# A change to a kernel

A Trainium2 kernel in raw Bass. Each change is traced through the code before it is run; then its result is given, and at the end why.

## The inputs

From the reference program:

~~~python
kernel_name = 'mk_conv_attn_hybrid_d4_conv_nchw256_r2_aa7cbd'
~~~

The reference program's inputs, by name, type and shape:

~~~text
x: float32 [4, 128, 32, 32]
L0_conv_gn_gamma: float32 [128]
L0_conv_gn_beta: float32 [128]
L0_conv_qkv_w: float32 [384, 128]
L0_conv_qkv_b: float32 [384]
L0_conv_proj_w: float32 [128, 128]
L0_conv_proj_b: float32 [128]
L1_conv_w_out: float32 [128, 128]
L1_conv_b_out: float32 [128]
L2_attn_w_qkv: float32 [128, 768]
L2_attn_w_out: float32 [256, 128]
L2_attn_b_out: float32 [128]
L2_ffn_Wr: float32 [128, 8]
L2_ffn_br: float32 [8]
L2_ffn_W1: float32 [8, 128, 128]
L2_ffn_b1: float32 [8, 128]
L2_ffn_g1: float32 [8, 128]
L2_ffn_be1: float32 [8, 128]
L2_ffn_m1: float32 [8, 128]
L2_ffn_v1: float32 [8, 128]
L2_ffn_W2: float32 [8, 128, 128]
L2_ffn_b2: float32 [8, 128]
L2_ffn_g2: float32 [8, 128]
L2_ffn_be2: float32 [8, 128]
L2_ffn_m2: float32 [8, 128]
L2_ffn_v2: float32 [8, 128]
L2_ffn_Wo: float32 [8, 128, 128]
L2_ffn_bo: float32 [8, 128]
L3_attn_g_in_w: float32 [384, 128]
L3_attn_g_in_b: float32 [384]
L3_attn_g_out_w: float32 [128, 128]
L3_attn_g_out_b: float32 [128]
L3_attn_t_in_w: float32 [384, 128]
L3_attn_t_in_b: float32 [384]
L3_attn_t_out_w: float32 [128, 128]
L3_attn_t_out_b: float32 [128]
L3_attn_fus_w1: float32 [256, 256]
L3_attn_fus_b1: float32 [256]
L3_attn_fus_w2: float32 [128, 256]
L3_attn_fus_b2: float32 [128]
L3_attn_ffn_w1: float32 [256, 128]
L3_attn_ffn_b1: float32 [256]
L3_attn_ffn_w2: float32 [128, 256]
L3_attn_ffn_b2: float32 [128]
L3_attn_gn_g: float32 [128]
L3_attn_gn_b: float32 [128]
L3_attn_fn_g: float32 [128]
L3_attn_fn_b: float32 [128]
L3_ffn_W_gat: float32 [128, 16]
L3_ffn_att_src: float32 [4, 4]
L3_ffn_att_dst: float32 [4, 4]
L3_ffn_b_gat: float32 [16]
L3_ffn_ln_gamma: float32 [16]
L3_ffn_ln_beta: float32 [16]
L3_ffn_W1: float32 [4, 128, 256]
L3_ffn_b1: float32 [4, 256]
L3_ffn_W2: float32 [4, 256, 128]
L3_ffn_b2: float32 [4, 128]
L3_ffn_edge_index: int32 [2, 524288]
~~~

## The kernel

This version passes the check below. Parts that the changes do not touch are left out, as marked.

~~~python
import itertools
from contextlib import ExitStack, contextmanager
import concourse.bass as bass
from concourse import mybir
F32 = mybir.dt.float32
BF16 = mybir.dt.bfloat16
I32 = mybir.dt.int32
ALU = mybir.AluOpType
ACT = mybir.ActivationFunctionType
AX = mybir.AxisListType
P = 128
B, IMG = 4, 32
N = IMG * IMG
NT = N // P
M = B * N
MT = M // P
BANK = 512
NC2 = N // BANK
ROW = 32
E1, E2 = 8, 4
# ... lines 21 to 24 left out
SERIAL = itertools.count()
# ... lines 26 to 29 left out
        sems = [c.enter_context(nc.semaphore(f"{n}_{next(SERIAL)}")) for n in names]
# ... lines 31 to 47 left out
        nc.all_engine_barrier(sem_only=True)
    nc.all_engine_barrier(sem_only=True)
def sbuf(nc, name, shape, dt):
    return nc.sbuf_tensor(f"{name}_{next(SERIAL)}", shape, dt)
def psum(nc, name, shape, dt):
    return nc.psum_tensor(f"{name}_{next(SERIAL)}", shape, dt)
# ... lines 54 to 61 left out
    def __init__(self, engine, sem):
        self.engine, self.sem, self.count = engine, sem, 0
    def add(self, instruction):
        instruction.then_inc(self.sem, 1)
        self.count += 1
# ... lines 67 to 72 left out
    def __init__(self, sem, each):
        self.sem, self.each = sem, each
    def wait(self, engine, b, count=None):
        engine.wait_ge(self.sem, b * self.each + (self.each if count is None else count))
class Bank:
    def __init__(self, psum, ready, off):
        self.psum, self.ready, self.off = psum, ready, off
# ... lines 80 to 92 left out
    def __init__(self, *programs):
        self.programs = [[start, start, program] for start, program in programs]
# ... lines 95 to 102 left out
def affine(nc, on_act, out, in_, scale=1.0, bias=0.0, func=ACT.Identity):
    if on_act:
        return nc.scalar.activation(out, in_, func, bias=bias, scale=scale)
    return nc.vector.tensor_scalar(out, in_, scale, bias, ALU.mult, ALU.add)
def product_pass(nc, ps, n, product, evacuate, by="ad"):
# ... lines 108 to 119 left out
        def _(act):
            for i in share["a"]:
                act.wait_ge(ready, i + 1)
                evacuate(True, i, ps[:, i % ring]).then_inc(by_act, 1)
        @block.vector
        def _(dve):
            for i in share["d"]:
                dve.wait_ge(ready, i + 1)
                evacuate(False, i, ps[:, i % ring]).then_inc(by_dve, 1)
def turn_tiles(nc, ps, ident, pairs, combine=None):
    def product(i, bank):
        for k, tile in enumerate(pairs[i][0]):
            last = nc.tensor.transpose(bank[0:tile.shape[1], k * P:(k + 1) * P], tile, ident[:])
        return last
# ... lines 134 to 144 left out
        link(nc.gpsimd.affine_select(out=out, in_=out, compare_op=compare, fill=fill, base=base,
                                     pattern=pattern, channel_multiplier=1))
# ... lines 147 to 155 left out
        link(nc.gpsimd.affine_select(out=view, in_=view, compare_op=ALU.is_ge, fill=0.0,
                                     base=size - 1, pattern=high, channel_multiplier=-1))
# ... lines 158 to 170 left out
        for part in range(3):
# ... lines 172 to 186 left out
C_G_IN = C_MOE + 80
C_G_OUT, C_T_IN, C_T_OUT, C_FUS1, C_FFN1, C_B1 = C_G_IN + 3, C_G_IN + 4, C_G_IN + 7, C_G_IN + 8, C_G_IN + 10, C_G_IN + 12
# ... lines 189 to 194 left out
        ps = c.enter_context(psum(nc, "ps_w", [P, 8, BANK], F32))
        rows = [(C_GN_G, w["L0_conv_gn_gamma"]), (C_GN_B, w["L0_conv_gn_beta"]), (C_QKV_B, w["L0_conv_qkv_b"]),
                (C_PROJ_B, w["L0_conv_proj_b"]), (C_L1_B, w["L1_conv_b_out"])]
# ... lines 198 to 233 left out
            def _(pool):
                nc.gpsimd.memset(table[:], 0.0).then_inc(cleared, 1)
                make_constants(nc, k, linker(pool, made))
            @block.sync
            def _(sp):
                for out, in_ in straight:
                    sp.dma_start(out, in_).then_inc(loaded, 16)
                sp.wait_ge(loaded, 16 * (len(straight) + len(sources) + n_row_loads))
# ... lines 242 to 260 left out
            def _(act):
                for j in range(2):
                    v = C_MOE + E1 * (4 + 5 * j)
                    nc.scalar.activation(k.bn[:, j, 0, :], k.cols[:, v:v + E1], ACT.Sqrt,
                                         bias=k.eps[:, 1:2]).then_inc(scaled, 1)
# ... lines 266 to 293 left out
        ps = c.enter_context(psum(nc, "gn_ps", [P, BANK], F32))
        block, chained, ready, averaged, rooted = c.enter_context(stage(nc, "chained", "moments", "averaged", "rooted"))
# ... lines 296 to 318 left out
        def _(pe):
            pe.wait_ge(ready, 1)
            nc.tensor.matmul(ps[:, 0:2], mean_matrix[:], s[:, 0:2], start=True, stop=True).then_inc(averaged, 1)
        @block.scalar
        def _(act):
            act.wait_ge(ready, 2)
            nc.scalar.activation(s[:, 6:7], s[:, 5:6], ACT.Sqrt, bias=k.eps[:, 0:1]).then_inc(rooted, 1)
def layer_norm(nc, k, x, out, gamma=None, beta=None, ps=None, turned=None):
    with ExitStack() as c:
        stats = c.enter_context(sbuf(nc, "ln_stats", [P, NT, 6], F32))
        s = c.enter_context(sbuf(nc, "ln_s", [P, NT, 2], F32))
        block, chained, collected, ready, rooted, normed, half_ready, turned_ready, off = c.enter_context(stage(
            nc, "chained", "collected", "variance", "rooted", "normed", "half_ready", "turned_ready", "off"))
        HALF = NT // 2
# ... lines 333 to 375 left out
STACK = 96
WIDTH = {16: 32, 32: 64}
VISIT = {16: 2, 32: 2}
# ... lines 379 to 412 left out
        def _(sp):
            for j in range(2):
                sp.wait_ge(split, j + 1)
                sp.dma_start(k.parts_dram[j].rearrange("s p n -> p s n"), parts[:, j]).then_inc(k.parted, 16)
# ... lines 417 to 419 left out
        for r, part in enumerate(blocks[j]):
# ... lines 421 to 427 left out
        def _(sp):
            start_stacks(sp, k, hd, 0)
        @block.scalar
        def _(act):
            start_stacks(act, k, hd, 1)
def dense_attention(nc, k, hd, o_cm, bias, w_out, finish, beside=None):
# ... lines 434 to 439 left out
    steps = [(g * share + j, m) for g in range(groups) for m in range(NT) for j in range(share)]
# ... lines 441 to 463 left out
    RING = 3
# ... lines 465 to 611 left out
            def carry_off(g):
                dve.wait_ge(mixed_ready, (ends[g] + 1) // visit)
                for n in range(NC2):
                    nc.vector.tensor_copy(rows_of_group(den, g, n),
                                          O[width * n + 32:width * (n + 1), :]).then_inc(off_by_dve, 1)
# ... lines 617 to 646 left out
            def _(pool):
                beside.split(pool, edges_loaded, edges_linked, edges_coded)
            @block.sync
            def _(sp):
                beside.load(sp, edges_loaded)
                beside.store(sp, edges_folded, edges_stored)
# ... lines 653 to 665 left out
    nc.all_engine_barrier(sem_only=True)
SPREAD = 5
def local_attention(nc, k, K, H, q, shifted_k, shifted_v, place, spread, w_out, out, mask=None, mirrored=False,
# ... lines 669 to 675 left out
    GR = SPREAD * H
    HALF = NT // 2
# ... lines 678 to 683 left out
        parts = c.enter_context(sbuf(nc, "loc_parts", [P, NT, groups, 3 * GR], BF16))
# ... lines 685 to 701 left out
            def half(x, u):
                return x[:, HALF * u:HALF * (u + 1)]
            def grouped(u):
                return half(att, u).rearrange("p t (g r) -> p (t g) r", r=GR)
            def part(i, u):
                return half(parts, u)[:, :, :, i * GR:(i + 1) * GR].rearrange("p t g r -> p (t g) r")
# ... lines 708 to 737 left out
                def _(pool):
                    nc.gpsimd.memset(padded[:], 0.0).then_inc(zeroed, 1)
# ... lines 740 to 860 left out
                def _(sp):
                    start_stacks(sp, k, next_stacks, 0)
                @block.scalar
                def _(act):
                    start_stacks(act, k, next_stacks, 1)
# ... lines 866 to 893 left out
def chunk(a, n, size=BANK):
    return a[:, n * size:(n + 1) * size]
def turn_image(nc, k, ps, x, out, combine=None):
    pairs = [([x[:, t, :] if len(x.shape) == 3 else chunk(x, t, P) for t in range(u, u + 4)],
              out[:, u:u + 4, :] if len(out.shape) == 3 else
              chunk(out, u // 4).rearrange("p (k n) -> p k n", n=P)) for u in range(0, NT, 4)]
    turn_tiles(nc, ps, k.ident, pairs, combine)
# ... lines 901 to 903 left out
        def _(act):
            for out, in_ in pairs[1::2]:
                nc.scalar.copy(out, in_).then_inc(by_act, 1)
        @block.vector
        def _(dve):
            for out, in_ in pairs[0::2]:
                nc.vector.tensor_copy(out, in_).then_inc(by_dve, 1)
# ... lines 911 to 923 left out
            def _(pool):
                nc.gpsimd.memset(k.stacks[STACK:STACK + 3, 1, 0:3], 1.0).then_inc(made, 1)
            @block.vector
            def _(dve):
                nc.vector.memset(k.stacks[STACK:STACK + 3, 1, 3:8], 1.0).then_inc(made, 1)
                nc.vector.memset(k.v_ext[:], 1.0).then_inc(made, 1)
# ... lines 930 to 935 left out
            def _(dve):
                nc.vector.memset(buffer[:], 0.0).then_inc(cleared, 1)
# ... lines 938 to 942 left out
        parts = c.enter_context(sbuf(nc, "l0_parts", [P, 2, 3, N], BF16))
# ... lines 944 to 957 left out
        ps = c.enter_context(psum(nc, "l0_ps", [P, 7, BANK], F32))
# ... lines 959 to 961 left out
def finish_attention(nc, k, b, x, edge_index):
    with ExitStack() as c:
        o_cm = c.enter_context(sbuf(nc, "l0_o", [P, N], F32))
        dense_attention(nc, k, 32, o_cm, k.cols[:, C_QKV_B + 2:C_QKV_B + 3], k.turned[:, 3, :],
# ... lines 966 to 968 left out
                        beside=EdgeSplit(nc, k, c, edge_index, b))
def local_attention_of_image(nc, k, b, x, pad):
    with ExitStack() as c:
        def sb(name, shape):
            return c.enter_context(sbuf(nc, name, shape, F32))
        group_norm(nc, k, x[:], pad[:, 2:2 + IMG, 2:2 + IMG], k.mean4, None, None)
        rows = BANK // IMG
# ... lines 976 to 978 left out
        def out(n, acc):
            return nc.vector.scalar_tensor_tensor(chunk(x, n), acc, k.cols[:, C_L1_B:C_L1_B + 1], chunk(x, n),
                                                  ALU.add, ALU.add)
# ... lines 982 to 987 left out
def linear_attention(nc, k, b):
    with ExitStack() as c:
        def sb(name, shape):
            return c.enter_context(sbuf(nc, name, shape, F32))
        G = 16
        t_tm, xn, xc = k.t_tm[:, b], sb("l2_xn", [P, NT, P]), sb("l2_xc", [P, N])
        kv, sq = sb("l2_kv", [P, NT, 4 * P]), sb("l2_sq", [P, NT, 4 * P])
        st = sb("l2_st", [P, NT, G])
        dots, mo, g = sb("l2_dots", [P, 2, P]), sb("l2_mo", [P, 2, P]), sb("l2_g", [P, P])
        ps = c.enter_context(psum(nc, "l2_ps", [P, 8, BANK], F32))
# ... lines 998 to 1054 left out
def mixture_weights(nc, k):
    with ExitStack() as c:
        feat = c.enter_context(sbuf(nc, "mw_feat", [P, N], F32))
        s = c.enter_context(sbuf(nc, "mw_s", [P, 2, NT], F32))
        ps = c.enter_context(psum(nc, "mw_ps", [P, 8, BANK], F32))
# ... lines 1060 to 1067 left out
        def product(i, bank):
# ... lines 1069 to 1075 left out
        with stage(nc, "chained", "exped") as (block, chained, exped):
            @block.vector
            def _(dve):
# ... lines 1079 to 1082 left out
                dve.wait_ge(exped, 1)
                link(nc.vector.tensor_reduce(s[:, 1], k.mix[:], AX.X, ALU.add))
                link(nc.vector.reciprocal(s[:, 1], s[:, 1]))
                link(nc.vector.tensor_tensor(k.mix[:], k.mix[:], s[:, 1].unsqueeze(2).broadcast_to([P, NT, E1]),
                                             ALU.mult))
            @block.scalar
            def _(act):
                act.wait_ge(chained, 2)
# ... lines 1091 to 1188 stand in the diff
    IN_GROUP = SHARE * NT
    STEPS = HEADS * NT
    VISIT, PROBS = 2, 4
    RING, HALVES = 2, 3
# ... lines 1193 to 1195 left out
    TURNS = 2 * STEPS
# ... lines 1197 to 1202 left out
    def __init__(self, nc, k, c):
        self.nc, self.k = nc, k
        def sb(name, shape, dt=F32):
            return c.enter_context(sbuf(nc, name, shape, dt))
# ... lines 1207 to 1217 left out
        self.parts, self.qk = sb("f_parts", [P, 3, N], BF16), sb("f_qk", [P, 2, N])
        self.lq, self.pads = sb("f_lq", [P, N]), sb("f_pads", [P, 2, N + 4])
        self.prod = sb("f_prod", [P, 2, N])
        self.rows, self.weighed = self.prod[0:self.ROWS, 0, :], self.prod[:].rearrange("p s (n q) -> p (s n) q", q=BANK)
# ... lines 1222 to 1224 left out
        self.hid, self.bent, self.straight = sb("f_hid", [P, 2, N]), sb("f_bent", [P, BANK]), sb("f_straight", [P, BANK])
        self.x2 = sb("f_x2", [P, NT, P])
# ... lines 1227 to 1261 left out
            def _(pe):
                nc.tensor.matmul(ps[:, 0:1], k.turned[:, k.t_g_out, :], k.cols[:, C_G_IN + 2:C_G_IN + 3], start=True,
                                 stop=True).then_inc(carried, 1)
        nc.all_engine_barrier(sem_only=True)
# ... lines 1266 to 1268 left out
        nc.all_engine_barrier(sem_only=True)
def fourth_layer_stream(nc, k, f, c):
    HD, HEADS, SHARE, GROUPS, IN_GROUP = f.HD, f.HEADS, f.SHARE, f.GROUPS, f.IN_GROUP
    STEPS, VISIT, PROBS, RING, HALVES, TURNS = f.STEPS, f.VISIT, f.PROBS, f.RING, f.HALVES, f.TURNS
    steps = [(b * HEADS + g * SHARE + j, m) for b in range(B) for g in range(GROUPS) for m in range(NT)
# ... lines 1274 to 1311 left out
    def semaphore(name):
        sem = c.enter_context(nc.semaphore(f"{name}_{next(SERIAL)}"))
        f.semaphores.append(sem.num)
        return sem
# ... lines 1316 to 1324 left out
    weighed, added = signal("weighed", 10), signal("added", 8)
# ... lines 1326 to 1330 left out
    dve_pre, dve_local, dve_tail, pool_pre, pool_tail = (
        semaphore(n) for n in ("dve_pre", "dve_local", "dve_tail", "pool_pre", "pool_tail"))
    x0 = Bank(side[:, 0], x0_ready, x0_off)
    x1 = Bank(side[:, 1], x1_ready, x1_off)
# ... lines 1335 to 1520 left out
        before, beside = starts(pre, local, tail)
# ... lines 1522 to 1656 left out
        def carry_off(group):
            act.wait_ge(mixed_ready, (last_step(group) + 1) // VISIT)
            if group >= 2:
                act.wait_ge(moved[group % 2], 16 * f.MOVES * (group // 2))
            nc.scalar.copy(f.raw[:, group % 2], O[:]).then_inc(o_off, 1)
        before, beside = starts(pre, local, tail)
# ... lines 1663 to 1684 left out
    def _(dve):
        link = linker(dve, parts_made)
# ... lines 1687 to 1709 left out
        def local(b):
            K, H = f.WINDOW, f.LOCAL_HEADS
# ... lines 1712 to 1791 left out
        before, beside = starts(pre, local, tail)
# ... lines 1793 to 1803 left out
    def _(pool):
# ... lines 1805 to 1844 left out
        def tail(b):
            xr, t_tm = f.xn[:, b % 3], k.t_tm[:, b]
# ... lines 1847 to 1873 left out
        before, beside = starts(pre, local, tail)
# ... lines 1875 to 1877 left out
    def _(sp):
        def pre(b):
            for j in range(2):
                yield 24 if j == 0 else 36
                split.wait(sp, b, j + 1)
                if b >= 2:
                    for loaded in stacked:
                        sp.wait_ge(loaded, 16 * f.LOADS * (b - 1))
                sp.dma_start(f.parts_dram[b % 2, j].rearrange("s p n -> p s n"), f.parts[:]).then_inc(parted.sem, 16)
# ... lines 1887 to 1889 left out
        def tail(b):
# ... lines 1891 to 1900 left out
            for h in range(HEADS):
                sp.dma_start(f.share_of[HD * h:HD * (h + 1), :],
                             f.inverse_dram[h].partition_broadcast(HD)).then_inc(share_in.sem, 16)
# ... lines 1904 to 1930 left out
        before, beside = starts(pre, local, tail)
# ... lines 1932 to 1934 left out
        for s in range(len(steps)):
# ... lines 1936 to 1940 left out
                    load_stacks(group + GROUPS)
            for n in range(NC2):
# ... lines 1943 to 1969 stand in the diff
BAND = MT // BANDS
SLOTS = 32
ALL = BANDS * SLOTS
FEAT = GH + GH * GE + GH
PIECE = EW // B
CLASSES = 8
# ... lines 1976 to 1981 left out
BY_CLASS, BY_OWNER = CLASSES * LIST, 16 * LIST
# ... lines 1983 to 2005 left out
class EdgeSplit:
    def __init__(self, nc, k, c, edge_index, i):
# ... lines 2008 to 2012 left out
        def sb(name, shape, dt=F32):
            return c.enter_context(sbuf(nc, name, shape, dt))
        self.raw = sb("es_raw", [P, 2, PIECE], I32)
        self.last, self.rest, self.t = sb("es_last", [P, PIECE]), sb("es_rest", [P, PIECE]), sb("es_t", [P, PIECE // 2])
        self.columns, self.candidates = sb("es_columns", [P, LAST_COLUMNS]), sb("es_candidates", [P, REST_COLUMNS])
        self.scratch, self.count = sb("es_scratch", [P, PIECE]), sb("es_count", [P, 2])
    def load(self, sp, loaded):
        for s in range(2):
            sp.dma_start(self.raw[:, s], self.ends[s]).then_inc(loaded, 16)
    def split(self, pool, loaded, linked, coded):
        nc, src, dst, last, rest = self.nc, self.raw[:, 0], self.raw[:, 1], self.last, self.rest
        link = linker(pool, linked)
        pool.wait_ge(loaded, 32)
# ... lines 2026 to 2033 left out
    def steps(self, dve, chained, coded, folded):
        nc, k = self.nc, self.k
        link = linker(dve, chained)
        dve.wait_ge(coded, 1)
        at = 0
# ... lines 2039 to 2042 left out
        at = 0
# ... lines 2044 to 2058 left out
    def store(self, sp, folded, stored):
# ... lines 2060 to 2070 left out
class FirstLists:
    def __init__(self, nc, k, c, r):
        self.nc, self.k, self.r = nc, k, r
        def sb(name, shape, dt=F32):
            return c.enter_context(sbuf(nc, name, shape, dt))
        self.columns, self.whole = sb("fl_columns", [P, B * LAST_COLUMNS]), sb("fl_whole", [P, 2, B * LAST_COLUMNS], I32)
        self.digits = sb("fl_digits", [P, 2, B * LAST_COLUMNS], BF16)
        self.x, self.list, self.scratch = sb("fl_x", [P, CANDIDATES]), sb("fl_list", [P, LIST]), sb("fl_s", [P, CANDIDATES])
    def load(self, sp, loaded):
        sp.dma_start(self.x[:], self.k.candidates_dram).then_inc(loaded, 16)
        sp.dma_start(self.columns[:], self.k.last_dram).then_inc(loaded, 16)
    def steps(self, dve, link, loaded, listed, left):
# ... lines 2083 to 2101 left out
    def store(self, sp, listed, left, stored):
# ... lines 2103 to 2112 left out
class ClassLists:
    def __init__(self, nc, k, c, r):
        self.nc, self.k = nc, k
        self.x, self.list, self.scratch = (c.enter_context(sbuf(nc, n, [P, w], F32)) for n, w in (
            ("cl_x", BY_CLASS), ("cl_list", LIST), ("cl_scratch", BY_CLASS)))
    def load(self, sp, loaded):
        for c in range(CLASSES):
            sp.dma_start(self.x[16 * c:16 * c + 16, :], spread_to_classes(self.k.lists[0], c)).then_inc(loaded, 16)
    def steps(self, dve, link, loaded, listed, left):
# ... lines 2122 to 2137 left out
    def store(self, sp, listed, left, stored):
        sp.wait_ge(listed, 1)
        sp.dma_start(self.k.lists[1], self.list[:]).then_inc(stored, 16)
        sp.wait_ge(left, 1)
        sp.dma_start(self.k.left_dram[:, LEFT_BY_CLASS:LEFT_BY_OWNER], self.x[:]).then_inc(stored, 16)
        sp.wait_ge(stored, 32)
OWNER_ROUNDS = 7
class OwnerLists:
    def __init__(self, nc, k, c, r):
        self.nc, self.k, self.r = nc, k, r
    def load(self, sp, loaded):
        for c in range(CLASSES):
            sp.dma_start(self.r.by_owner[16 * c:16 * c + 16, :], spread_to_owners(self.k.lists[1], c)).then_inc(loaded, 16)
    def steps(self, dve, link, loaded, listed, left):
        nc, k, x, found = self.nc, self.k, self.r.by_owner[:], self.r.found
# ... lines 2153 to 2160 left out
    def store(self, sp, listed, left, stored):
        pass
class OwnedSlots:
    def __init__(self, nc, k, c, r):
        self.nc, self.k, self.r = nc, k, r
        def sb(name, shape, dt=F32):
            return c.enter_context(sbuf(nc, name, shape, dt))
        self.scratch, self.banded = sb("os_scratch", [P, BY_OWNER]), sb("os_banded", [P, BANDS, LIST])
        self.code, self.f, self.whole = sb("os_code", [P, ALL]), sb("os_f", [P, 2, ALL]), sb("os_whole", [P, 2, ALL], I32)
    def load(self, sp, loaded):
        pass
    def steps(self, dve, link, loaded, listed, left):
        nc, k, x, found, banded = self.nc, self.k, self.r.by_owner[:], self.r.found, self.banded
# ... lines 2174 to 2180 left out
        nc.vector.tensor_copy(self.scratch[:, 0:1], found[:, 0:1]).then_inc(left, 1)
# ... lines 2182 to 2187 left out
        dve.wait_ge(left, 1)
        count_left(nc, k, link, banded[:].rearrange("p g n -> p (g n)"), self.scratch[:, 0:BANDS * LIST])
        nc.vector.tensor_copy(self.scratch[:, 0:1], found[:, 0:1]).then_inc(left, 1)
        yield
        dve.wait_ge(left, 2)
        decode(nc, k, link, self.code, self.f, self.whole, k.slot_from, k.slot_tile)
    def store(self, sp, listed, left, stored):
        sp.wait_ge(left, 1)
        sp.dma_start(self.k.left_dram[:, LEFT_BY_OWNER:LEFT_BANDED], self.r.by_owner[:]).then_inc(stored, 16)
        sp.wait_ge(left, 2)
        sp.dma_start(self.k.left_dram[:, LEFT_BANDED:LEFT], self.banded[:].rearrange("p g n -> p (g n)")).then_inc(stored, 16)
        sp.wait_ge(stored, 32)
# ... lines 2200 to 2213 left out
def count_laps(nc, k, link):
    rows, stored = k.laps[:, 0:1], k.laps[:, 1:2]
    link(nc.vector.tensor_scalar(k.laps[:, 2:3], rows, 1.0, 32.0, ALU.min, ALU.mult))
    link(nc.vector.tensor_scalar(k.laps[:, 3:4], rows, 4.0, 1.0, ALU.mult, ALU.add))
    link(nc.vector.tensor_tensor(rows, k.laps[:, 2:3], k.laps[:, 3:4], ALU.add))
    link(nc.vector.tensor_scalar(stored, stored, 1.0, float(WINDOWS - 1), ALU.min, ALU.mult))
    link(nc.vector.tensor_scalar(stored, stored, 1.0, None, ALU.add))
# ... lines 2221 to 2234 stand in the diff
        def _(pool):
            nc.gpsimd.iota(whole[:, 0:1], [[0, 1]], base=0, channel_multiplier=OWNED).then_inc(made, 1)
            nc.gpsimd.iota(k.tiles[:], [[1, MT]], base=1, channel_multiplier=0,
                           allow_small_or_imprecise_dtypes=True).then_inc(made, 1)
# ... lines 2239 to 2256 left out
    link(nc.vector.tensor_scalar(scratch, candidates, low, None, ALU.is_gt, ALU.add, accum_out=out))
# ... lines 2258 to 2262 left out
class Taking:
    def __init__(self, nc, k, e, c):
        self.nc, self.k, self.e = nc, k, e
        def sb(name, shape, dt=F32):
            return c.enter_context(sbuf(nc, name, shape, dt))
# ... lines 2268 to 2284 left out
    def exponents(self, act, g, shifted, exped):
        act.wait_ge(shifted, g + 1)
        self.nc.scalar.activation(self.n[:, 1], self.n[:, 1], ACT.Exp).then_inc(exped, 1)
        self.nc.scalar.activation(self.p[:], self.z[:], ACT.Exp).then_inc(exped, 1)
    def band(self, dve, link, g, packed, shifted, exped, banded):
# ... lines 2290 to 2297 left out
        best, change, total, part, own = (n[:, i] for i in range(5))
# ... lines 2299 to 2333 left out
class Refill:
    def __init__(self, nc, k, c, window):
        self.nc, self.k = nc, k
        def sb(name, shape, dt=F32):
            return c.enter_context(sbuf(nc, name, shape, dt))
# ... lines 2339 to 2344 left out
    def load(self, sp, loaded):
        for here, there in self.places:
            sp.dma_start(here, there).then_inc(loaded, 16)
    def store(self, sp, drawn, stored, spread):
# ... lines 2349 to 2379 left out
def take_in_slots(nc, k, e, window):
    with ExitStack() as c:
        def sb(name, shape, dt=F32):
            return c.enter_context(sbuf(nc, name, shape, dt))
# ... lines 2384 to 2388 left out
        rows, last_row = sb("ts_rows", [P, MT, FEAT]), sb("ts_last", [P, FEAT])
        n = sb("ts_n", [P, 3, GH, MT])
        ps = c.enter_context(psum(nc, "ts_ps", [P, 2, BANK], F32))
# ... lines 2392 to 2405 left out
        def _(pool):
            t.gather(pool, gathered)
# ... lines 2408 to 2485 left out
def choose_experts(nc, k, e):
    with ExitStack() as c:
        def sb(name, shape):
            return c.enter_context(sbuf(nc, name, shape, F32))
# ... lines 2490 to 2499 stand in the diff
            link(nc.vector.tensor_tensor(both[:, 2], k.shift[:], e.shift[:], ALU.max))
            link(nc.vector.tensor_tensor(both[:, 0], k.shift[:], both[:, 2], ALU.subtract))
            nc.vector.tensor_tensor(both[:, 1], e.shift[:], both[:, 2], ALU.subtract).then_inc(final, 1)
            dve.wait_ge(exped, 1)
            for den, num, part in ((k.den, k.num, both[:, 0]), (e.den, e.num, both[:, 1])):
# ... lines 2505 to 2521 left out
            nc.vector.tensor_reduce(st[:, 1], sq[:], AX.X, ALU.add).then_inc(final, 1)
            dve.wait_ge(rooted, 1)
# ... lines 2524 to 2539 left out
            nc.vector.tensor_tensor(s[:], s[:], st[:, 3].unsqueeze(1).broadcast_to([P, GE, MT]), ALU.subtract).then_inc(final, 1)
            dve.wait_ge(exped, 2)
# ... lines 2542 to 2544 left out
            nc.vector.tensor_tensor(s[:], s[:], st[:, 4].unsqueeze(1).broadcast_to([P, GE, MT]), ALU.mult).then_inc(chosen, 1)
        @block.sync
        def _(sp):
# ... lines 2548 to 2562 stand in the diff
            nc.scalar.activation(both[:, 0:2], both[:, 0:2], ACT.Exp).then_inc(exped, 1)
            act.wait_ge(final, 2)
# ... lines 2565 to 2572 stand in the diff
    with stage(nc) as (block,):
        @block.sync
        def _(sp):
            sp.dma_start(k.x1[:], w["L3_ffn_W1"].rearrange("e d h -> d e h")).then_inc(k.late, 16)
            sp.dma_start(k.x2[:], w["L3_ffn_W2"].rearrange("e (s h) d -> h e s d", h=P)).then_inc(k.late, 16)
            sp.dma_start(k.x2_b[:], w["L3_ffn_b2"]).then_inc(k.late, 16)
    e = Edges()
    e.shift, e.den, e.a_dst = (sb(f"own_{n}", [P, GH, MT]) for n in ("shift", "den", "a_dst"))
    e.num = sb("own_num", [P, GE, GH, MT])
    laps = nc.values_load(k.laps_int[0:1, 0:1], min_val=0, max_val=8 * EDGES)
    windows = nc.values_load(k.laps_int[0:1, 1:2], min_val=0, max_val=WINDOWS)
    nc.all_engine_barrier(sem_only=True)
# ... lines 2585 to 2601 stand in the diff
    with ExitStack() as c:
        def sb(name, shape, dt=F32):
            return c.enter_context(sbuf(nc, name, shape, dt))
        k = Kept()
        k.xn_cm = sb("xn_cm", [P, B, N])
        k.x_cm = k.xn_cm
        k.t_tm = sb("t_tm", [P, B, NT, P])
        k.left, k.bounds, k.band_low, k.tiles = (sb(n, [P, w]) for n, w in (
            ("left", 3), ("bounds", 4), ("band_low", BANDS + 1), ("tiles", MT)))
# ... lines 2611 to 2614 left out
        k.ident, k.place32 = sb("ident", [P, P]), sb("place32", [P, 9 * 4])
# ... lines 2616 to 2620 left out
        k.cols, k.qb, k.bn = sb("cols", [P, P]), sb("qb", [P, 8]), sb("bn", [P, 2, 2, E1])
        k.ident_b = sb("ident_b", [P, P], BF16)
# ... lines 2623 to 2628 stand in the diff
        k.rows, k.wide = sb("rows", [1, 2, P]), sb("wide", [P, 6, P])
        k.last_dram = nc.dram_tensor("last_columns", [P, B * LAST_COLUMNS], F32).ap()
        k.candidates_dram = nc.dram_tensor("candidates", [P, CANDIDATES], F32).ap()
        k.left_dram = nc.dram_tensor("left_codes", [P, LEFT], F32).ap()
        k.digits_dram = nc.dram_tensor("last_digits", [P, 2, B * LAST_COLUMNS], BF16).ap()
# ... lines 2634 to 2639 stand in the diff
                return c2.enter_context(sbuf(nc, name, shape, F32))
            k.mean16, k.mean4, k.block32 = (sb2(n, [P, P]) for n in ("mean16", "mean4", "block32"))
            k.place16 = sb2("place16", [P, 25 * 8])
            k.spread16 = c2.enter_context(sbuf(nc, "spread16", [120, SPREAD * P], BF16))
            k.w_kv, k.w_o2 = sb2("w_kv", [P, 4 * P]), sb2("w_o2", [P, 2, P])
            k.m1, k.m2, k.mo = (sb2(n, [P, E1, P]) for n in ("m1", "m2", "mo"))
            k.mo_b, k.wr, k.mix, k.mix_t = sb2("mo_b", [E1, P]), sb2("wr", [P, E1]), sb2("mix", [P, NT, E1]), sb2("mix_t", [E1, N])
            load_weights(nc, k, w)
            make_bounds(nc, k)
            first_layers(nc, k, w["L3_ffn_edge_index"])
# ... lines 2650 to 2662 stand in the diff
L1_conv_b_out L2_attn_w_qkv L2_attn_w_out L2_attn_b_out L2_ffn_Wr L2_ffn_br L2_ffn_W1 L2_ffn_b1 L2_ffn_g1 L2_ffn_be1
L2_ffn_m1 L2_ffn_v1 L2_ffn_W2 L2_ffn_b2 L2_ffn_g2 L2_ffn_be2 L2_ffn_m2 L2_ffn_v2 L2_ffn_Wo L2_ffn_bo L3_attn_g_in_w
# ... lines 2665 to 2679 left out
~~~

## The check

Each version is built for the chip and then run in the instruction-level simulator with its race detector on. The run must end, and the outputs must be finite and agree with the reference within bounds. A version can fail by a data race, a semaphore race, a deadlock, NaN or inf, wrong values, a read of memory that it has not written, or a refusal by the build. The simulator fills memory that was never written with NaN and refuses most reads of bytes that still belong to an earlier tile.

## Change 1, to the kernel above

~~~diff
--- before.py
+++ after.py
@@ -1091,98 +1091,104 @@
                 nc.scalar.activation(k.mix[:], k.mix[:], ACT.Exp).then_inc(exped, 1)
         turn_tiles(nc, ps, k.ident, [([k.mix[:, t] for t in range(u, u + 4)],
                                       k.mix_t[:, u * P:(u + 4) * P].rearrange("p (k n) -> p k n", n=P)) for u in (0, 4)])
-def mixture(nc, k, xc, t_tm, weight, weight_t, experts, bias, hidden, out_parts, beside=None):
+def batch_normed_mixtures(nc, k):
     with ExitStack() as c:
-        ps = c.enter_context(psum(nc, "mx_ps", [P, 8, BANK], F32))
-        def bias_product(i, bank):
-            for t in range(4):
-                last = nc.tensor.matmul(bank[:, t * P:(t + 1) * P], chunk(weight_t, 4 * i + t, P), bias, start=True,
-                                        stop=True)
-            return last
-        product_pass(nc, ps, 2, bias_product, lambda on_act, i, bank: nc.vector.tensor_tensor(
-            t_tm[:, 4 * i:4 * i + 4].rearrange("p t n -> p (t n)"), bank,
-            t_tm[:, 4 * i:4 * i + 4].rearrange("p t n -> p (t n)"), ALU.add), by="d")
-        n_h = hidden.n
-        block, hidden_ready, hidden_off, out_ready, added, loaded, chained, listed, left, stored = c.enter_context(
-            stage(nc, "hidden_ready", "hidden_off", "out_ready", "added", "loaded", "chained", "listed", "left", "stored"))
-        RING = 6
+        def sb(name, shape, dt=F32):
+            return c.enter_context(sbuf(nc, name, shape, dt))
+        r = Routing()
+        r.by_owner, r.found = sb("by_owner", [P, BY_OWNER]), sb("found", [P, LIST])
+        parts = [part(nc, k, c, r) for part in (FirstLists, ClassLists, OwnerLists, OwnedSlots)]
+        mix, h1, h2 = sb("bm_mix", [P, E1, N]), sb("bm_h1", [P, N]), sb("bm_h2", [P, 2, N])
+        ps = c.enter_context(psum(nc, "bm_ps", [P, 8, BANK], F32))
+        (block, hidden_ready, hidden_off, weighed, out_ready, added, mix_out, chained, *sems) = c.enter_context(
+            stage(nc, "hidden_ready", "hidden_off", "weighed", "out_ready", "added", "mix_out", "chained",
+                  *(f"mix_in_{e}" for e in range(E1)), *(f"{n}_{i}" for i in range(len(parts)) for n in ("loaded", "listed", "left", "stored"))))
+        mix_in, of_part = sems[:E1], [sems[E1 + 4 * i:E1 + 4 * i + 4] for i in range(len(parts))]
+        HIDDEN, runs = 4, B * E1
+        def out_bank(b, u):
+            return ps[:, HIDDEN + 2 * (b % 2) + u]
+        def half(x, u):
+            return chunk(h2[:, x % 2], u)
         @block.tensor
         def _(pe):
-            for e in range(experts + 1):
-                if e < experts:
-                    for i in range(n_h):
-                        g = e * n_h + i
-                        if g >= RING:
-                            pe.wait_ge(hidden_off, g - RING + 1)
-                        need = hidden.needs(i)
-                        if need is not None:
-                            pe.wait_ge(hidden_off, e * n_h + need + 1)
-                        hidden.product(e, i, ps[:, g % RING]).then_inc(hidden_ready, 1)
-                if e >= 1:
-                    for u in range(2):
-                        o = 2 * (e - 1) + u
-                        pe.wait_ge(hidden_off, e * n_h)
-                        if o >= 2:
-                            pe.wait_ge(added, 4 * (o - 1))
-                        for t in range(4):
-                            parts = out_parts(e - 1, 4 * u + t)
-                            for j, (lhs, rhs) in enumerate(parts):
-                                last = nc.tensor.matmul(ps[:, 6 + u, t * P:(t + 1) * P], lhs, rhs, start=(j == 0),
-                                                        stop=(j == len(parts) - 1))
-                        last.then_inc(out_ready, 1)
+            def hidden(x, i):
+                b, e = divmod(x, E1)
+                g = 4 * x + i
+                if g >= HIDDEN:
+                    pe.wait_ge(hidden_off, g - HIDDEN + 1)
+                if i < 2:
+                    w1, inner = k.m1[:, e], chunk(k.xn_cm[:, b], i)
+                else:
+                    pe.wait_ge(hidden_off, 4 * x + i - 1)
+                    w1, inner = k.m2[:, e], chunk(h1, i - 2)
+                nc.tensor.matmul(ps[:, g % HIDDEN], w1, inner, start=True, stop=True).then_inc(hidden_ready, 1)
+            def out(x, u):
+                b, e = divmod(x, E1)
+                bank = out_bank(b, u)
+                if e == 0:
+                    if b >= 2:
+                        pe.wait_ge(added, 2 * (b - 2) + u + 1)
+                    for t in range(4):
+                        nc.tensor.matmul(bank[:, t * P:(t + 1) * P], chunk(k.mix_t, 4 * u + t, P), k.mo_b[:],
+                                         start=(t == 0), stop=False)
+                pe.wait_ge(weighed, 2 * x + u + 1)
+                for t in range(4):
+                    last = nc.tensor.matmul(bank[:, t * P:(t + 1) * P], chunk(half(x, u), t, P), k.mo[:, e], start=False,
+                                            stop=(e == E1 - 1 and t == 3))
+                if e == E1 - 1:
+                    last.then_inc(out_ready, 1)
+            for x in range(runs + 1):
+                for u in range(2):
+                    if x < runs:
+                        hidden(x, 2 * u)
+                        hidden(x, 2 * u + 1)
+                    if x >= 1:
+                        out(x - 1, u)
         @block.scalar
         def _(act):
-            for e in range(experts):
-                for i in range(n_h):
-                    g = e * n_h + i
-                    if i == 0 and e >= 2:
-                        act.wait_ge(out_ready, 2 * (e - 1))
-                    act.wait_ge(hidden_ready, g + 1)
-                    hidden.evacuate(e, i, ps[:, g % RING]).then_inc(hidden_off, 1)
-        if beside is not None:
-            @block.sync
-            def _(sp):
-                beside.load(sp, loaded)
-                beside.store(sp, listed, left, stored)
+            for x in range(runs):
+                e = x % E1
+                for i in range(4):
+                    j, n = divmod(i, 2)
+                    act.wait_ge(hidden_ready, 4 * x + i + 1)
+                    nc.scalar.activation(chunk(h1, n) if j == 0 else half(x, n), ps[:, (4 * x + i) % HIDDEN], ACT.Relu,
+                                         bias=k.bn[:, j, 1, e:e + 1], scale=k.bn[:, j, 0, e:e + 1]).then_inc(hidden_off, 1)
+        @block.sync
+        def _(sp):
+            sp.dma_start(k.mix_dram, k.mix_t[:]).then_inc(mix_out, 16)
+            parts[0].load(sp, of_part[0][0])
+            sp.wait_ge(mix_out, 16)
+            for e in range(E1):
+                sp.dma_start(mix[:, e], k.mix_dram[e].partition_broadcast(P)).then_inc(mix_in[e], 16)
+            for i, (part, (loaded, listed, left, stored)) in enumerate(zip(parts, of_part)):
+                if i >= 1:
+                    part.load(sp, loaded)
+                part.store(sp, listed, left, stored)
         @block.vector
         def _(dve):
-            if beside is not None:
-                beside_steps = beside.steps(dve, linker(dve, chained), loaded, listed, left)
-            for e in range(experts):
+            link = linker(dve, chained)
+            def lists():
+                for part, (loaded, listed, left, stored) in zip(parts, of_part):
+                    yield from part.steps(dve, link, loaded, listed, left)
+            def add(b, u):
+                rows = k.t_tm[:, b, 4 * u:4 * u + 4].rearrange("p t n -> p (t n)")
+                dve.wait_ge(out_ready, 2 * b + u + 1)
+                nc.vector.tensor_tensor(rows, out_bank(b, u), rows, ALU.add).then_inc(added, 1)
+            steps = lists()
+            for x in range(runs):
+                b, e = divmod(x, E1)
                 for u in range(2):
-                    if beside is not None:
-                        next(beside_steps, None)
-                    dve.wait_ge(out_ready, 2 * e + u + 1)
-                    for t in range(4):
-                        tt = 4 * u + t
-                        if e >= 1:
-                            dve.wait_ge(added, 8 * (e - 1) + tt + 1)
-                        nc.vector.scalar_tensor_tensor(t_tm[:, tt], ps[:, 6 + u, t * P:(t + 1) * P],
-                                                       weight[:, tt, e:e + 1], t_tm[:, tt], ALU.mult,
-                                                       ALU.add).then_inc(added, 1)
-            if beside is not None:
-                for _ in beside_steps:
-                    pass
-class Hidden:
-    def __init__(self, n, needs, product, evacuate):
-        self.n, self.needs, self.product, self.evacuate = n, needs, product, evacuate
-def batch_normed_mixture(nc, k, b, beside):
-    with ExitStack() as c:
-        t_tm, xc = k.t_tm[:, b], k.xn_cm[:, b]
-        h1 = c.enter_context(sbuf(nc, "bm_h1", [P, N], F32))
-        h2 = c.enter_context(sbuf(nc, "bm_h2", [P, 2, N], F32))
-        def product(e, i, bank):
-            if i < 2:
-                return nc.tensor.matmul(bank, k.m1[:, e], chunk(xc, i), start=True, stop=True)
-            return nc.tensor.matmul(bank, k.m2[:, e], chunk(h1, i % 2), start=True, stop=True)
-        def evacuate(e, i, bank):
-            out = chunk(h1, i) if i < 2 else h2[:, e % 2, (i % 2) * BANK:(i % 2 + 1) * BANK]
-            j = i // 2
-            return nc.scalar.activation(out, bank, ACT.Relu, bias=k.bn[:, j, 1, e:e + 1], scale=k.bn[:, j, 0, e:e + 1])
-        hidden = Hidden(4, lambda i: None if i < 2 else i - 2, product, evacuate)
-        mixture(nc, k, xc, t_tm, k.mix, k.mix_t, E1, k.mo_b[:], hidden,
-                lambda e, t: [(h2[:, e % 2, t * P:(t + 1) * P], k.mo[:, e])],
-                beside=beside)
+                    if b == 0:
+                        dve.wait_ge(mix_in[e], 16)
+                    dve.wait_ge(hidden_off, 4 * x + 2 + u + 1)
+                    nc.vector.tensor_tensor(half(x, u), half(x, u), chunk(mix[:, e], u), ALU.mult).then_inc(weighed, 1)
+                    next(steps, None)
+                    if b >= 1 and e == 1:
+                        add(b - 1, u)
+            for _ in steps:
+                pass
+            for u in range(2):
+                add(B - 1, u)
 ROOT_MAGIC = float(0x5f3759df)
 class Fourth:
     HD, HEADS, SHARE, GROUPS = 16, 8, 2, 4
@@ -1943,27 +1949,85 @@
                 beside.turn(NC2 * s + n)
         move(all_groups - 1)
         beside.finish()
-def gelu_mixture(nc, k, b, out):
+def gelu_mixtures(nc, k, out):
     with ExitStack() as c:
-        t_tm, xc, gates, gates_t = k.t_tm[:, b], k.xn_cm[:, b], k.gates[:, b], k.gates_t[:, b]
         hid = c.enter_context(sbuf(nc, "gm_h", [P, 2, 2, N], F32))
-        def product(e, i, bank):
-            half, n = divmod(i, 2)
-            return nc.tensor.matmul(bank, k.x1[:, e, half * P:(half + 1) * P], chunk(xc, n), start=True, stop=True)
-        def evacuate(e, i, bank):
-            half, n = divmod(i, 2)
-            return nc.scalar.activation(chunk(hid[:, e % 2, half], n), bank, ACT.Gelu,
-                                        bias=k.cols[:, C_B1 + 2 * e + half:C_B1 + 2 * e + half + 1])
-        hidden = Hidden(4, lambda i: None, product, evacuate)
-        mixture(nc, k, xc, t_tm, gates, gates_t, E2, k.x2_b[:], hidden,
-                lambda e, t: [(hid[:, e % 2, s, t * P:(t + 1) * P], k.x2[:, e, s]) for s in range(2)])
-        with ExitStack() as c2:
-            ps = c2.enter_context(psum(nc, "gm_ps2", [P, 8, BANK], F32))
-            turn_image(nc, k, ps, t_tm, xc)
-        with stage(nc) as (block,):
-            @block.sync
-            def _(sp):
-                sp.dma_start(out[b].rearrange("c h w -> c (h w)"), xc).then_inc(k.stored, 16)
+        ps = c.enter_context(psum(nc, "gm_ps", [P, 8, BANK], F32))
+        block, hidden_ready, hidden_off, weighed, out_ready, out_off = c.enter_context(stage(
+            nc, "hidden_ready", "hidden_off", "weighed", "out_ready", "out_off"))
+        HIDDEN, runs = 4, B * E2
+        def out_bank(b, n):
+            return ps[:, HIDDEN + 2 * (b % 2) + n]
+        def columns(x, n):
+            return hid[:, x % 2, :, n * BANK:(n + 1) * BANK]
+        @block.tensor
+        def _(pe):
+            def hidden(x, n):
+                b, e = divmod(x, E2)
+                for half in range(2):
+                    g = 4 * x + 2 * n + half
+                    if g >= HIDDEN:
+                        pe.wait_ge(hidden_off, g - HIDDEN + 1)
+                    nc.tensor.matmul(ps[:, g % HIDDEN], k.x1[:, e, half * P:(half + 1) * P], chunk(k.xn_cm[:, b], n),
+                                     start=True, stop=True).then_inc(hidden_ready, 1)
+            def product(x, n):
+                b, e = divmod(x, E2)
+                bank = out_bank(b, n)
+                if e == 0:
+                    if b >= 2:
+                        pe.wait_ge(out_off, 2 * (b - 2) + n + 1)
+                    for t in range(4):
+                        nc.tensor.matmul(bank[:, t * P:(t + 1) * P], k.t_tm[:, b, 4 * n + t, :], k.ident[:],
+                                         start=(t == 0), stop=False)
+                    nc.tensor.matmul(bank, k.x2_b[:], chunk(k.gates_t[:, b], n), start=False, stop=False)
+                pe.wait_ge(weighed, 2 * x + n + 1)
+                for half in range(2):
+                    last = nc.tensor.matmul(bank, k.x2[:, e, half], columns(x, n)[:, half], start=False,
+                                            stop=(e == E2 - 1 and half == 1))
+                if e == E2 - 1:
+                    last.then_inc(out_ready, 1)
+            pe.wait_ge(k.late, 48)
+            pe.wait_ge(k.gates_t_in, 16)
+            for x in range(runs + 1):
+                for n in range(2):
+                    if x < runs:
+                        hidden(x, n)
+                    if x >= 1:
+                        product(x - 1, n)
+        @block.scalar
+        def _(act):
+            for x in range(runs):
+                e = x % E2
+                for n in range(2):
+                    for half in range(2):
+                        g = 4 * x + 2 * n + half
+                        act.wait_ge(hidden_ready, g + 1)
+                        at = C_B1 + 2 * e + half
+                        nc.scalar.activation(columns(x, n)[:, half], ps[:, g % HIDDEN], ACT.Gelu,
+                                             bias=k.cols[:, at:at + 1]).then_inc(hidden_off, 1)
+        @block.vector
+        def _(dve):
+            def carry_off(b, n):
+                dve.wait_ge(out_ready, 2 * b + n + 1)
+                nc.vector.tensor_copy(chunk(k.xn_cm[:, b], n), out_bank(b, n)).then_inc(out_off, 1)
+            for x in range(runs):
+                b, e = divmod(x, E2)
+                for n in range(2):
+                    dve.wait_ge(k.gates_in[x], 16)
+                    dve.wait_ge(hidden_off, 4 * x + 2 * (n + 1))
+                    gate = chunk(k.gates_wide[:, b, e], n).unsqueeze(1).broadcast_to([P, 2, BANK])
+                    nc.vector.tensor_tensor(columns(x, n), columns(x, n), gate, ALU.mult).then_inc(weighed, 1)
+                    if b >= 1 and e == 1:
+                        carry_off(b - 1, n)
+            for n in range(2):
+                carry_off(B - 1, n)
+        @block.sync
+        def _(sp):
+            for b in range(B):
+                image = out[b].rearrange("c h w -> c (h w)")
+                for n in range(2):
+                    sp.wait_ge(out_off, 2 * b + n + 1)
+                    sp.dma_start(chunk(image, n), chunk(k.xn_cm[:, b], n)).then_inc(k.stored, 16)
 ROUNDS = 12
 LIST = 8 * ROUNDS
 BANDS = 4
@@ -2221,14 +2285,6 @@
     link(nc.vector.tensor_copy(k.laps_int[:], k.laps[:, 0:2]))
 class Routing:
     pass
-def experts_and_edges(nc, k):
-    with ExitStack() as c:
-        r = Routing()
-        r.by_owner, r.found = (c.enter_context(sbuf(nc, n, [P, w], F32)) for n, w in (
-            ("by_owner", BY_OWNER), ("found", LIST)))
-        for b, part in enumerate((FirstLists, ClassLists, OwnerLists, OwnedSlots)):
-            with ExitStack() as c2:
-                batch_normed_mixture(nc, k, b, part(nc, k, c2, r))
 def make_bounds(nc, k):
     with sbuf(nc, "bounds_int", [P, 2], I32) as whole, stage(nc, "made", "chained") as (block, made, chained):
         @block.gpsimd
@@ -2490,10 +2546,8 @@
         agg, sq = sb("ch_agg", [P, MT, GH * GE]), sb("ch_sq", [P, MT, GH * GE])
         st, both = sb("ch_st", [P, 6, MT]), sb("ch_both", [P, 3, GH, MT])
         s, rank = sb("ch_s", [P, GE, MT]), sb("ch_rank", [P, GE, MT])
-        ps = c.enter_context(psum(nc, "ch_ps", [P, BANK], F32))
-        block, chained, rooted, exped, final, chosen, stored, loaded, gates_ready, gates_off = c.enter_context(stage(
-            nc, "chained", "rooted", "exped", "final", "chosen", "stored", "loaded", "gates_ready",
-            "gates_off"))
+        block, chained, rooted, exped, final, chosen, stored = c.enter_context(stage(
+            nc, "chained", "rooted", "exped", "final", "chosen", "stored"))
         @block.vector
         def _(dve):
             link = linker(dve, chained)
@@ -2548,15 +2602,11 @@
             sp.wait_ge(chosen, 1)
             sp.dma_start(k.gates_dram.rearrange("v (p t) -> p v t", t=MT), s[:]).then_inc(stored, 16)
             sp.wait_ge(stored, 16)
-            sp.dma_start(k.gates_t[:].rearrange("v b n -> v (b n)"), k.gates_dram).then_inc(loaded, 16)
-        @block.tensor
-        def _(pe):
-            pe.wait_ge(loaded, 16)
+            sp.dma_start(k.gates_t[:].rearrange("v b n -> v (b n)"), k.gates_dram).then_inc(k.gates_t_in, 16)
             for b in range(B):
-                for t in range(NT):
-                    at = (b * NT + t) * E2
-                    last = nc.tensor.transpose(ps[:, at:at + E2], k.gates_t[:, b, t * P:(t + 1) * P], k.ident[0:E2, 0:E2])
-            last.then_inc(gates_ready, 1)
+                for v in range(E2):
+                    sp.dma_start(k.gates_wide[:, b, v], k.gates_dram[v, b * N:(b + 1) * N].partition_broadcast(
+                        P)).then_inc(k.gates_in[b * E2 + v], 16)
         @block.scalar
         def _(act):
             act.wait_ge(final, 1)
@@ -2565,8 +2615,6 @@
             nc.scalar.activation(st[:, 1], st[:, 1], ACT.Sqrt, bias=k.eps[:, 0:1], scale=1.0 / 16).then_inc(rooted, 1)
             act.wait_ge(final, 3)
             nc.scalar.activation(s[:], s[:], ACT.Exp).then_inc(exped, 1)
-            act.wait_ge(gates_ready, 1)
-            nc.scalar.copy(k.gates[:].rearrange("p b t v -> p (b t v)"), ps[:, 0:MT * E2]).then_inc(gates_off, 1)
 class Edges:
     pass
 def route(nc, k, w, sb):
@@ -2585,17 +2633,13 @@
     with loop(nc, 0, windows) as window:
         with loop(nc, 0, laps):
             take_in_slots(nc, k, e, window)
-    k.gates_t, k.gates = sb("gates_t", [E2, B, N]), sb("gates", [P, B, NT, E2])
+    k.gates_t, k.gates_wide = sb("gates_t", [E2, B, N]), sb("gates_wide", [P, B, E2, N])
     choose_experts(nc, k, e)
-    with stage(nc) as (block,):
-        @block.tensor
-        def _(pe):
-            pe.wait_ge(k.late, 48)
 def wait_for_output(nc, k):
     with stage(nc) as (block,):
         @block.sync
         def _(sp):
-            sp.wait_ge(k.stored, 16 * B)
+            sp.wait_ge(k.stored, 32 * B)
 class Kept:
     pass
 def build(nc, w, out):
@@ -2623,6 +2667,8 @@
         k.parts_dram = nc.dram_tensor("parts_dram", [2, 3, P, N], BF16).ap()
         k.stored = c.enter_context(nc.semaphore("stored"))
         k.late = c.enter_context(nc.semaphore("late"))
+        k.gates_t_in = c.enter_context(nc.semaphore("gates_t_in"))
+        k.gates_in = [c.enter_context(nc.semaphore(f"gates_in_{i}")) for i in range(B * E2)]
         k.parted = c.enter_context(nc.semaphore("parted"))
         k.stacked = [c.enter_context(nc.semaphore(f"stacked_{g}")) for g in range(2)]
         k.w_gat, k.gat = sb("w_gat", [P, FEAT]), sb("gat", [P, 5, GH * GE])
@@ -2634,6 +2680,7 @@
         k.lists = [nc.dram_tensor(f"lists_{i}", [P, LIST], F32).ap() for i in range(2)]
         k.drawn_dram = nc.dram_tensor("drawn", [P, 8], F32).ap()
         k.features = nc.dram_tensor("features", [M, FEAT], F32).ap()
+        k.mix_dram = nc.dram_tensor("mix", [E1, N], F32).ap()
         k.gates_dram = nc.dram_tensor("gates", [E2, M], F32).ap()
         with ExitStack() as c2:
             def sb2(name, shape):
@@ -2650,13 +2697,11 @@
             with loop(nc, 0, B) as b:
                 linear_attention(nc, k, b)
             mixture_weights(nc, k)
-            experts_and_edges(nc, k)
+            batch_normed_mixtures(nc, k)
         fourth_layer(nc, k)
         k.x1, k.x2, k.x2_b = sb("x1", [P, E2, 2 * P]), sb("x2", [P, E2, 2, P]), sb("x2_b", [E2, P])
         route(nc, k, w, sb)
-        for b in range(B):
-            gelu_mixture(nc, k, b, out)
-            nc.all_engine_barrier(sem_only=True)
+        gelu_mixtures(nc, k, out)
         wait_for_output(nc, k)
         LAST_STAGE.close()
 NAMES = """x L0_conv_gn_gamma L0_conv_gn_beta L0_conv_qkv_w L0_conv_qkv_b L0_conv_proj_w L0_conv_proj_b L1_conv_w_out
~~~

### Trace

1. Hunks in order.
 - `mixture`, `Hidden` and `batch_normed_mixture` become `batch_normed_mixtures`: one stage for 32 runs, all four list parts allocated at once, new `bm_mix`, banks 0-3 for hidden and 4-7 for output, 31 semaphores.
 - `gelu_mixture` becomes `gelu_mixtures`: 16 runs, `gm_h`, 8 banks, five stage semaphores, and output halves stored by DMA.
 - `experts_and_edges` goes.
 - `choose_experts` loses `ch_ps`, the PE transposes and the ACT copy, and gains 16 broadcast DMAs into `gates_wide`.
 - `route` loses the PE stage that waits on `k.late`.
 - `wait_for_output` waits for `32 * B`.
 - `build` adds `gates_t_in`, 16 `gates_in` and `mix_dram`.

2. Unpacking. In the first stage, seven names follow `block`, then 8 `mix_in`, then 16. `sems[:E1]` and slices of four in the order loaded, listed, left, stored match the generator. The `choose_experts` stage has six names and six targets after `block`. Both agree.

3. First mixture, PE order. Trip x=0: hidden g=0,1 into banks 0,1, then g=2 waits `hidden_off` 4*0+2-1=1 and g=3 waits 2. ACT increments `hidden_off` after each bank, in the order i=0..3, so h1 half 0 is written at 1 and half 1 at 2. At x=1, g=4 waits `g - HIDDEN + 1` = 1, so bank 0 is free. At x=31, g=127 waits 124 for its bank and 126 for h1. ACT needs only `hidden_ready`, so hidden work never depends on the Vector engine.

4. Can ACT overwrite h1 or h2 too early? h1 half n of run x is written after `hidden_ready` 4x+n+1, and its reader, hidden(x-1, 2+n), is an earlier matmul; the Trainium skill's TensorE page has matmuls finish in program order. h2 slot x%2, half n, is written after `hidden_ready` 4x+3+n. PE issues hidden(x,2) after out(x-2,0) and out(x-2,1), which stand in trip x-1. Those had waited on `weighed`, so the multiply of run x-2 is done too. Both reuses are ordered.

5. Multiply. DVE waits `4 * x + 2 + u + 1`; for x=0,u=0 that is 3, the count after i=2. For x=31,u=1 it is 128. PE waits `weighed` 2x+u+1, last value 64. `mix[:, e]` is waited for by `mix_in[e]` during b=0, and later images reuse the same bytes behind that wait in DVE order. SP writes `mix_dram`, waits `mix_out` 16, then broadcasts, each load on its own semaphore. `k.mix_t` was finished in the preceding stage.

6. Accumulation. Bias matmuls use `start=(t == 0)`. The first clears the written bits of the whole bank on four quadrants; t=1..3 find clear bits and overwrite. Expert matmuls with `start=False` then add on set bits. Could another start fall in this bank meanwhile? Hidden uses 0-3 and the next image uses the other pair, so no. Image 2 reuses banks 4,5 after `added` 2*(0)+u+1, incremented by `add(0,u)`. Leaving stop off for columns t=0..2 costs nothing on trn2, where the PSUM page says the last flag has no effect.

7. Algebra and deadlock. Scaling h2 columns by the token's weight before `k.mo` equals scaling product rows. `mix_t` chunk [8,128] against `mo_b` [8,128] gives the same bias as before. `add(b-1,u)` runs at x=8b+1 and waits for out(8b-1,u), issued in PE trip 8b; its `weighed` came at x=8b-1. At b=1,u=0: `out_ready` 1 needs `weighed` 15, already given. No cycle. The add has one PSUM input and one SBUF input.

8. Lists now share a stage. One `link` and one `chained` count continue over all parts, and each part has its own four semaphores. SP runs load, store, load, store; `ClassLists.store` ends in `sp.wait_ge(stored, 32)`, so `lists[1]` has landed before `OwnerLists.load` reads it. `FirstLists.store` and the end of `OwnerLists.steps` are left out; nothing printed shows an unordered handoff. Could DVE block on `loaded` while SP waits for DVE? SP's `mix_in` loads precede `store`, and each part's load precedes its steps' need, with no PE involved. 64 `next` calls plus the draining loop finish all steps.

9. Space. `bm_mix` is 32 KiB, h1 and h2 12 KiB, printed list buffers about 24 KiB beside those of `FirstLists`, whose widths are left out. `gates_wide` is 4*4*1024*4 = 64 KiB, beside 16 KiB each of `xn_cm`, `t_tm`, `gates_t` and `gm_h`. The complete totals cannot be formed; the visible ones sit well below 208 KiB. The semaphore total cannot be formed either; 31 plus 17 is modest against the 256 on the core, of which some are reserved.

10. Second mixture. t_tm as stationary against `ident` gives [channel, token]; four such fill the bank. `x2_b` [4,128] with `gates_t` [4,512] adds the bias, and `x2[:, e, half]` with `columns(x, n)[:, half]` adds [128,512]. All share partition start 0 and write 512 fp32, one bank. `start=(t == 0)` works as in step 6. The residual now enters through PE rather than through the DVE adds onto `t_tm`; the sum is the same.

11. Its reuse. hid slot x%2 is rewritten after hidden(x,n), issued after product(x-2,0..1). DVE waits `4 * x + 2 * (n + 1)`: x=0,n=0 gives 2, both halves of n=0. x=15,n=1 gives 64. `carry_off(b-1,n)` at x=4b+1 waits `out_ready` 2(b-1)+n+1, from PE trip 4b, whose `weighed` is already given. Product(8,n) waits `out_off` n+1, given at x=5.

12. Does `carry_off` overwrite `xn_cm[:, b]` while PE still reads it as input? All hidden matmuls of image b precede product(4b+3,n) in PE order, and `out_ready` rides on that product. SP stores each half after `out_off` 2b+n+1. Eight stores give 128 = `32 * B`.

13. Gates. SP waits `stored` 16 on the `gates_dram` write, then loads. PE waits `k.gates_t_in` 16 and `k.late` 48, three DMAs, before any use of x1, x2 or x2_b; that replaces the removed stage. DVE waits `gates_in[x]`, index b*E2+v, which agrees with x. These semaphores outlive their stage, and each receives one DMA. The removed ACT waits on `gates_ready` go with their producer.

14. Weighing. No fault is found in printed lines. Left-out handoffs between list parts and total space are the residual risks. The riskiest new access is the overwrite of `xn_cm` by `carry_off`, closed by `dve.wait_ge(out_ready, 2 * b + n + 1)` with PE's ordered completion. The forecast is a pass.

Verdict before the run: it passes the check (chance of passing: 82 in 100).

### Result

The version passed the check.

## Why change 1 passed

A near version failed with a semaphore race:

~~~text
SemaphoreRace: DVE (I-5873) waits for semaphore $137 mix_in_364 >= 16, which can be met by SP (I-5829) (incremented it to 16) and also by SP (I-5831) (incremented it to 48): on hardware the wait may pass after either.
~~~

From that version to this one (the hunks that bear on the fault; 3 others are left out):

~~~diff
--- before.py
+++ after.py
@@ -1101,8 +1101,8 @@
         mix, h1, h2 = sb("bm_mix", [P, E1, N]), sb("bm_h1", [P, N]), sb("bm_h2", [P, 2, N])
         ps = c.enter_context(psum(nc, "bm_ps", [P, 8, BANK], F32))
-        (block, hidden_ready, hidden_off, weighed, out_ready, added, mix_out, mix_in, chained, *of_parts) = c.enter_context(
-            stage(nc, "hidden_ready", "hidden_off", "weighed", "out_ready", "added", "mix_out", "mix_in", "chained",
-                  *(f"{n}_{i}" for i in range(len(parts)) for n in ("loaded", "listed", "left", "stored"))))
-        of_part = [of_parts[4 * i:4 * i + 4] for i in range(len(parts))]
+        (block, hidden_ready, hidden_off, weighed, out_ready, added, mix_out, chained, *sems) = c.enter_context(
+            stage(nc, "hidden_ready", "hidden_off", "weighed", "out_ready", "added", "mix_out", "chained",
+                  *(f"mix_in_{e}" for e in range(E1)), *(f"{n}_{i}" for i in range(len(parts)) for n in ("loaded", "listed", "left", "stored"))))
+        mix_in, of_part = sems[:E1], [sems[E1 + 4 * i:E1 + 4 * i + 4] for i in range(len(parts))]
         HIDDEN, runs = 4, B * E1
         def out_bank(b, u):
@@ -1160,5 +1160,5 @@
             sp.wait_ge(mix_out, 16)
             for e in range(E1):
-                sp.dma_start(mix[:, e], k.mix_dram[e].partition_broadcast(P)).then_inc(mix_in, 16)
+                sp.dma_start(mix[:, e], k.mix_dram[e].partition_broadcast(P)).then_inc(mix_in[e], 16)
             for i, (part, (loaded, listed, left, stored)) in enumerate(zip(parts, of_part)):
                 if i >= 1:
@@ -1988,5 +1988,5 @@
                     last.then_inc(out_ready, 1)
             pe.wait_ge(k.late, 48)
-            pe.wait_ge(k.gates_in, 16)
+            pe.wait_ge(k.gates_t_in, 16)
             for x in range(runs + 1):
                 for n in range(2):
@@ -2014,5 +2014,5 @@
                 b, e = divmod(x, E2)
                 for n in range(2):
-                    dve.wait_ge(k.gates_in, 16 * (x + 2))
+                    dve.wait_ge(k.gates_in[x], 16)
                     dve.wait_ge(hidden_off, 4 * x + 2 * (n + 1))
                     gate = chunk(k.gates_wide[:, b, e], n).unsqueeze(1).broadcast_to([P, 2, BANK])
@@ -2603,9 +2603,9 @@
             sp.dma_start(k.gates_dram.rearrange("v (p t) -> p v t", t=MT), s[:]).then_inc(stored, 16)
             sp.wait_ge(stored, 16)
-            sp.dma_start(k.gates_t[:].rearrange("v b n -> v (b n)"), k.gates_dram).then_inc(k.gates_in, 16)
+            sp.dma_start(k.gates_t[:].rearrange("v b n -> v (b n)"), k.gates_dram).then_inc(k.gates_t_in, 16)
             for b in range(B):
                 for v in range(E2):
                     sp.dma_start(k.gates_wide[:, b, v], k.gates_dram[v, b * N:(b + 1) * N].partition_broadcast(
-                        P)).then_inc(k.gates_in, 16)
+                        P)).then_inc(k.gates_in[b * E2 + v], 16)
         @block.scalar
         def _(act):
@@ -2668,5 +2668,6 @@
         k.stored = c.enter_context(nc.semaphore("stored"))
         k.late = c.enter_context(nc.semaphore("late"))
-        k.gates_in = c.enter_context(nc.semaphore("gates_in"))
+        k.gates_t_in = c.enter_context(nc.semaphore("gates_t_in"))
+        k.gates_in = [c.enter_context(nc.semaphore(f"gates_in_{i}")) for i in range(B * E2)]
         k.parted = c.enter_context(nc.semaphore("parted"))
         k.stacked = [c.enter_context(nc.semaphore(f"stacked_{g}")) for g in range(2)]
~~~

The easiest place to break was the set of broadcast loads of the mixture weights. SP starts eight DMAs into `mix[:, e]` back to back, with no wait between them, while DVE consumes them one at a time. Here each load has its own semaphore, `.then_inc(mix_in[e], 16)`, and DVE waits `dve.wait_ge(mix_in[e], 16)`, so only that load's full count can meet the wait.

The near version put all eight on one `mix_in`; the lines of its DVE waits are not printed, but the message shows one for 16. Its message names that semaphore: the wait for 16 can be met by the DMA that brought it to 16 and also by one that brought it to 48. The DMA page of the Trainium skill gives the ground: a DMA's increments arrive engine by engine, so two DMAs in flight on one semaphore can fill each other's count, and its advice is one semaphore per in-flight slot.

The second mixture had the same shape: `k.gates_in` served the `gates_t` load and sixteen broadcasts, with waits of `16 * (x + 2)`. It is now split into `k.gates_t_in` and `k.gates_in[x]`. No message shows that fault alone (not run).

Three hunks of that diff are left out, so what else differed between the two versions is not shown.

On a chip. No chip run of this version is shown, and a pass in the simulator leaves that open.

The trace in hindsight. The forecast was right. Steps 5 and 13 decided it: "each load on its own semaphore" and "each receives one DMA" are the real protection, though step 14 ranked the `xn_cm` overwrite as riskiest instead. The last sentence of step 3 is false: PE issues `hidden(x, 2)` behind `out(x - 1, 0)`, which waits on `weighed`, so hidden work does wait for DVE through PE's order, and step 4 itself rests on such an order. Recounted: 8 plus 16 semaphores after seven names, `hidden_off` 128 and `weighed` 64 at the last trips, eight output stores giving 128. Steps 8 and 9 rested on left-out lines of the list parts and on totals that could not be formed; the pass settles space and the build, and it settles the list handoffs for the simulator only.

To carry over. When a change issues several DMAs without waits between them and consumes them one by one, check that each load in flight has its own semaphore, since a running total on a shared one can be met by a later load's increments.
